# A change to a kernel

A Trainium2 kernel in raw Bass. Each change is traced through the code before it is run; then its result is given, and at the end why.

## The inputs

From the reference program:

~~~python
kernel_name = 'mk_macaron_d2_jaxref_r8_8a33c1'
~~~

The reference program's inputs, by name, type and shape:

~~~text
L0_attn_x: float32 [4, 512, 128]
L0_attn_in_proj_w: float32 [512, 128]
L0_attn_conv_w: float32 [256, 1, 4]
L0_attn_conv_b: float32 [256]
L0_attn_x_proj_w: float32 [33, 256]
L0_attn_dt_proj_w: float32 [256, 1]
L0_attn_dt_proj_b: float32 [256]
L0_attn_A_log: float32 [256, 16]
L0_attn_D: float32 [256]
L0_attn_out_proj_w: float32 [128, 256]
L0_ffn_w1_w: float32 [512, 128]
L0_ffn_w1_s: float32 [512]
L0_ffn_w2_w: float32 [512, 128]
L0_ffn_w2_s: float32 [512]
L0_ffn_h1_w: float32 [512, 512]
L0_ffn_h1_s: float32 [512]
L0_ffn_h2_w: float32 [512, 512]
L0_ffn_h2_s: float32 [512]
L0_ffn_w3_w: float32 [128, 512]
L0_ffn_w3_s: float32 [128]
L1_attn_Wq: float32 [128, 1024]
L1_attn_bq: float32 [1024]
L1_attn_Wkv: float32 [128, 256]
L1_attn_bkv: float32 [256]
L1_attn_Wo: float32 [1024, 128]
L1_ffn_gate_w: float32 [64, 128]
L1_ffn_gate_bias: float32 [64]
L1_ffn_Wg: float32 [64, 88, 128]
L1_ffn_Wu: float32 [64, 88, 128]
L1_ffn_Wd: float32 [64, 128, 88]
L1_ffn_Sg: float32 [176, 128]
L1_ffn_Su: float32 [176, 128]
L1_ffn_Sd: float32 [128, 176]
~~~

## The kernel

This version passes the check below. Parts that the changes do not touch are left out, as marked.

~~~python
from contextlib import ExitStack
import numpy as np
import concourse.bass as bass
from concourse import mybir
P = 128
T = 512
NB = 4
NT = T * NB
HID = 512
HC = HID // P
DS = 16
MC = 2
HEADS = 8
E, I = 64, 88
NG = 8
CH = E * I // P
PAIRS = CH // 2
NTT = NT // P
EPS = 1e-5
NEG = -1e30
GONE = -3e38
F32 = mybir.dt.float32
F32R = mybir.dt.float32r
ACT = mybir.ActivationFunctionType
ALU = mybir.AluOpType
AX = mybir.AxisListType.X
C_W1, C_W2, C_H1, C_H2, C_W3 = 0, 4, 8, 12, 16
C_CONV, C_CB, C_DTW, C_DTB, C_D = 17, 25, 27, 29, 31
C_ALOG, C_BQ, C_BK, C_EPS = 33, 65, 73, 74
NCOL = 75
R_GB, R_BV, NROW = 0, 64, 192
K_ID, K_MASK, K_PE, K_TIE, K_ID64, K_ID32, NCONST = 0, 128, 256, 768, 832, 896, 928
W_G, W_U, W_H1, W_H2, W_3, NW = 0, 512, 1024, 3072, 5120, 5632
M_IN, M_X, M_OUT, NM = 0, 512, 578, 834
A_Q, A_K, A_V, A_O, NA = 0, 1024, 1152, 1280, 2304
S_R, S_G, S_U, NS = 0, 64, 240, 416
def program(nc, d):
    ctx = ExitStack()
    with ctx:
        def keeper(stack):
            return lambda name, shape, dt=F32: stack.enter_context(nc.sbuf_tensor(name, shape, dt))
        def sem(name):
            return ctx.enter_context(nc.semaphore(name))
        sb = keeper(ctx)
        x = sb("x", [P, NT])
        xn_hi = sb("xn_hi", [P, NT], F32R)
        xn_lo = sb("xn_lo", [P, NT], F32R)
        ln_c = sb("ln_c", [P, NT])
        ln_t = sb("ln_t", [P, NT])
        cols = sb("cols", [P, NCOL])
# ... lines 51 to 87 left out
        with ExitStack() as layer:
# ... lines 89 to 111 left out
            with ExitStack() as s:
# ... lines 113 to 119 left out
                p32 = fb("p32", [P, 4, T])
                pt_hi, pt_lo = fb("pt_hi", [P, 3, T], F32R), fb("pt_lo", [P, 3, T], F32R)
                o_hi, o_lo = fb("o_hi", [P, 2, T], F32R), fb("o_lo", [P, 2, T], F32R)
                st = fb("st", [P, 2, 4, 4])
                maskr, idr = fb("maskr", [P, P], F32R), fb("idr", [P, P], F32R)
        ps = ctx.enter_context(nc.psum_tensor("ps", [P, 8, T], F32))
        ident = const[:, K_ID:K_ID + P]
# ... lines 127 to 136 left out
            def __init__(self, sems, base):
                self.sems, self.base = sems, base
            def __getitem__(self, name):
                return self.sems[name]
            def __call__(self, name, n):
                return self.sems[name], self.base[name] + n
        def group(tag, counts, runs):
            sems = {n: sem(f"{tag}_{n}") for n in counts}
            primed.extend(sems.values())
            return [Signals(sems, {n: 1 + k * c for n, c in counts.items()}) for k in range(runs)]
        primed, primed_all = [], sem("primed_all")
        TILES = 2 * NB + CH * NB
        ROUTE_STEPS = 26
        LN = group("ln", dict.fromkeys("mean centred squared var dev inv diag spread normed xn_hi xn_lo".split(), NB), 6)
# ... lines 151 to 156 left out
        M, = group("mix", dict.fromkeys((
            "raw_in w_hi w_lo dt_w sel_set inproj zproj biased conv xc sz xc_hi xc_lo bcdt "
            "bc_hi bc_lo v nabs e ln dt du b_spread c_spread da db h c_copy hc y_sum ylin "
            "gated g_hi g_lo out x_new aexp bc_zero dt_b").split(), 0), 1)
        A, = group("att", dict.fromkeys((
            "mask xb_hi xb_lo kv k32 k_hi k_lo v32 v_hi v_lo qp q32 q_hi q_lo s "
            "mx nmx p inv pn pt pt_hi pt_lo o o_hi o_lo y x_new").split(), 0), 1)
        block = ctx.enter_context(nc.Block())
        def end_phase(eng):
            eng.drain().then_inc(phase_end, 1)
        def start_phase(eng, k):
            eng.wait_ge(phase_end, 4 * k)
        def cut(b):
            return slice(b * T, (b + 1) * T)
        def mm3(pe, out, w_hi, w_lo, x_hi, x_lo, start, stop):
            pe.matmul(out, w_hi, x_hi, start=start, stop=False, skip_group_check=True)
            pe.matmul(out, w_hi, x_lo, start=False, stop=False, skip_group_check=True)
            return pe.matmul(out, w_lo, x_hi, start=False, stop=stop, skip_group_check=True)
        def split_hi(act, hi, full):
            return act.activation(hi, full, ACT.Identity)
        def split_lo(eng, lo, full, hi):
            return eng.tensor_tensor(lo, full, hi.bitcast(F32), ALU.subtract)
        def ln_pe(pe, L):
            def mean(b):
                pe.matmul(ps[:, b, :], mean_w[:, :], x[:, cut(b)], start=True, stop=True).then_inc(L["mean"], 1)
            def var(b):
                pe.wait_ge(*L("squared", b + 1))
                for t in range(4):
                    tt = slice(b * T + t * P, b * T + (t + 1) * P)
                    last = pe.matmul(ps[:, 4 + b, t:t + 1], ln_t[:, tt], mean_w[:, 0:1], start=True, stop=True, skip_group_check=True)
                last.then_inc(L["var"], 1)
            def spread(b):
                pe.wait_ge(*L("diag", b + 1))
                pe.matmul(ps[:, 4 + b, :], mean_w[:, :], ln_t[:, cut(b)], start=True, stop=True).then_inc(L["spread"], 1)
            mean(0)
            mean(1)
# ... lines 193 to 202 left out
        def banks_free(pe, L):
            pe.wait_ge(*L("centred", NB))
            pe.wait_ge(*L("normed", NB))
        def ln_dve(dve, L):
            def centre(b):
                dve.wait_ge(*L("mean", b + 1))
                dve.tensor_tensor(ln_c[:, cut(b)], x[:, cut(b)], ps[:, b, :], ALU.subtract).then_inc(L["centred"], 1)
            def diagonal(b):
                r = rstd[:, 4 * b:4 * b + 4]
                dve.wait_ge(*L("dev", b + 1))
                dve.reciprocal(r, r).then_inc(L["inv"], 1)
                dve.wait_ge(*L("inv", b + 1))
                dve.scalar_tensor_tensor(ln_t[:, cut(b)].rearrange("p (t n) -> p t n", t=4), ident.unsqueeze(1).broadcast_to([P, 4, P]),
                                         float(P), r.unsqueeze(2).broadcast_to([P, 4, P]), ALU.mult, ALU.mult).then_inc(L["diag"], 1)
            def normalise(b):
                dve.wait_ge(*L("spread", b + 1))
                dve.tensor_tensor(ln_c[:, cut(b)], ln_c[:, cut(b)], ps[:, 4 + b, :], ALU.mult).then_inc(L["normed"], 1)
            centre(0)
            centre(1)
# ... lines 222 to 231 left out
        def ln_act(act, L):
            def square(b):
                act.wait_ge(*L("centred", b + 1))
                act.activation(ln_t[:, cut(b)], ln_c[:, cut(b)], ACT.Square).then_inc(L["squared"], 1)
            def deviation(b):
                act.wait_ge(*L("var", b + 1))
                act.activation(rstd[:, 4 * b:4 * b + 4], ps[:, 4 + b, 0:4], ACT.Sqrt, bias=cols[:, C_EPS:C_EPS + 1]).then_inc(L["dev"], 1)
            def high(b):
                act.wait_ge(*L("normed", b + 1))
                split_hi(act, xn_hi[:, cut(b)], ln_c[:, cut(b)]).then_inc(L["xn_hi"], 1)
            square(0)
            square(1)
# ... lines 244 to 299 left out
            def split(i, layer_, o):
                q = 4 * layer_ + o
                dve.tensor_copy(hid_hi[:, layer_, o, :], f_h[:, o, :]).then_inc(S["hid_hi"], 1)
                dve.wait_ge(*S("hid_hi", 12 * i + q + 1))
                split_lo(dve, hid_lo[:, layer_, o, :], f_h[:, o, :], hid_hi[:, layer_, o, :]).then_inc(S["hid_lo"], 1)
# ... lines 305 to 318 left out
                dve.scalar_tensor_tensor(x[:, blk], ps[:, 3, :], w3_half[:, :], x[:, blk], ALU.mult, ALU.add).then_inc(S["x_new"], 1)
# ... lines 320 to 479 left out
                dve.tensor_tensor(x[:, blk], x[:, blk], ps[:, 6, :], ALU.add).then_inc(M["x_new"], 1)
# ... lines 481 to 488 left out
        SHARED = 2 * NB
        PER = 2 * NB
# ... lines 491 to 644 left out
        def moe_dve(dve, S):
# ... lines 646 to 650 left out
            NGT = NTT * NG
# ... lines 652 to 655 left out
            def out_of(tile, lo, n):
                return tile[:, lo:lo + NGT * n].rearrange("p (g k) -> p g k", k=n)
# ... lines 658 to 711 left out
            def gate(t, buf, rows_):
                dve.wait_ge(*S("up", t + 1))
                dve.wait_ge(*S("silu", t + 1))
                if not (isinstance(t, int) and t < 2):
                    dve.wait_ge(*S("weighted", t - 1))
                dve.tensor_tensor(e_p[0:rows_, buf % 2, :], e_s[0:rows_, buf, :], ps[0:rows_, 5, :], ALU.mult).then_inc(S["gated"], 1)
                dve.wait_ge(*S("gated", t + 1))
                if not (isinstance(t, int) and t < 4):
# ... lines 720 to 723 left out
            with dve.Fori(0, PAIRS) as i:
                for j in range(PER):
                    t = PER * i + SHARED + j
                    gate(t, j % 4, P)
                    dve.wait_ge(*S("spread", PER * i + j + 1))
                    dve.tensor_tensor(e_h[:, j % 4, :], e_p[:, j % 2, :], ps[:, 6, :], ALU.mult).then_inc(S["weighted"], 1)
            for b in range(NB):
                dve.wait_ge(*S("down", SHARED + PER * (PAIRS - 1) + NB + b + 1))
                dve.scalar_tensor_tensor(x[:, cut(b)], ps[:, b, :], 0.5, x[:, cut(b)], ALU.mult, ALU.add).then_inc(S["x_new"], 1)
        def moe_load_small(sp, S):
            sp.dma_start(s_raw[:, :], d["l1_small"]).then_inc(S["small_in"], 16)
            sp.dma_start(sd_raw[:, :, :], d["sd"]).then_inc(S["small_in"], 16)
# ... lines 736 to 747 left out
        SCALE = float(P) ** -0.5
        S_AT = {0: (1, 384), 1: (2, 0), 2: (1, 0), 3: (0, 0)}
        PT_AT = {0: (3, 0), 1: (4, 0), 2: (2, 256), 3: (4, 384)}
        def scores_at(r):
            bank, lo = S_AT[r]
            return ps[:, bank, lo:lo + P * (r + 1)]
        S_BANKS = ((3,), (2, 0), (1,))
        PT_UNITS = ((3, 0, T), (4, 0, T), (2, 256, 256))
        PT_PART = {0: (0, 0), 1: (1, 0), 2: (2, 0), 3: (1, 384)}
        def pt_psum(unit):
            bank, lo, n = PT_UNITS[unit]
            return ps[:, bank, lo:lo + n]
        def pt_at(kb):
            bank, lo = PT_AT[kb]
            return ps[:, bank, lo:lo + T - P * kb]
        def att_pe(pe, L):
            def q_proj(i, h):
                pe.wait_ge(*A("q32", 8 * i + h))
                w = slice(A_Q + h * P, A_Q + (h + 1) * P)
                mm3(pe, ps[:, 5, :], ah[:, w], al[:, w], xb_hi[:, :], xb_lo[:, :], True, True).then_inc(A["qp"], 1)
            def score(i, h):
                pe.wait_ge(*A("q_lo", 8 * i + h + 1))
                pe.wait_ge(*A("p", 4 * (8 * i + h)))
                for bank, tiles in enumerate(S_BANKS):
                    if bank == 2:
                        pe.wait_ge(*A("pt_lo", 3 * (8 * i + h)))
                    for r in tiles:
                        n = P * (r + 1)
                        q = slice(r * P, n)
                        out = scores_at(r)
                        pe.matmul(out, q_hi[:, h % 2, q], k_hi[:, 0:n], start=True, stop=False, skip_group_check=True)
                        pe.matmul(out, q_hi[:, h % 2, q], k_lo[:, 0:n], start=False, stop=False, skip_group_check=True)
                        pe.matmul(out, q_lo[:, h % 2, q], k_hi[:, 0:n], start=False, stop=False, skip_group_check=True)
                        last = pe.matmul(out[:, r * P:n], idr[:, :], maskr[:, :], start=False, stop=True, skip_group_check=True)
                    last.then_inc(A["s"], 1)
            def turn(i, h):
                pe.wait_ge(*A("pn", 4 * (8 * i + h) + 4))
                pe.wait_ge(*A("pt_lo", 3 * (8 * i + h)))
                for tiles in ((0,), (1, 3), (2,)):
                    for kb in tiles:
                        for r in range(kb, 4):
                            last = pe.transpose(pt_at(kb)[:, (r - kb) * P:(r - kb + 1) * P], p32[:, r, kb * P:(kb + 1) * P], ident)
                    last.then_inc(A["pt"], 1)
            def values(i, h):
                pe.wait_ge(*A("o_lo", 8 * i + h))
                for kb in range(4):
                    unit, lo = PT_PART[kb]
                    if kb < 3:
                        pe.wait_ge(*A("pt_lo", 3 * (8 * i + h) + kb + 1))
                    n = T - kb * P
                    last = mm3(pe, ps[:, 6, kb * P:T], v_hi[:, kb, :], v_lo[:, kb, :], pt_hi[:, unit, lo:lo + n],
                               pt_lo[:, unit, lo:lo + n], kb == 0, kb == 3)
                last.then_inc(A["o"], 1)
            def out_proj(i, h):
                pe.wait_ge(*A("o_lo", 8 * i + h + 1))
                if h == 0:
                    pe.wait_ge(*A("x_new", i))
                w = slice(A_O + h * P, A_O + (h + 1) * P)
                mm3(pe, ps[:, 7, :], ah[:, w], al[:, w], o_hi[:, h % 2, :], o_lo[:, h % 2, :], h == 0, h == HEADS - 1)\
                    .then_inc(A["y"], 1)
            pe.wait_ge(*A("mask", 2))
            pe.wait_ge(a_lo, 1)
            banks_free(pe, L)
            with pe.Fori(0, NB) as i:
                pe.wait_ge(*A("xb_lo", i + 1))
                pe.wait_ge(*A("q32", 8 * i))
                pe.wait_ge(*A("o_lo", 8 * i))
                w = slice(A_K, A_K + P)
                mm3(pe, ps[:, 5, :], ah[:, w], al[:, w], xb_hi[:, :], xb_lo[:, :], True, True).then_inc(A["kv"], 1)
                w = slice(A_V, A_V + P)
                for t in range(4):
                    tt = slice(t * P, (t + 1) * P)
                    out = ps[:, 6, tt]
                    pe.matmul(out, xb_hi[:, tt], ah[:, w], start=True, stop=False, skip_group_check=True)
                    pe.matmul(out, xb_hi[:, tt], al[:, w], start=False, stop=False, skip_group_check=True)
                    last = pe.matmul(out, xb_lo[:, tt], ah[:, w], start=False, stop=True, skip_group_check=True)
                last.then_inc(A["kv"], 1)
                pe.wait_ge(*A("k32", i + 1))
                q_proj(i, 0)
                pe.wait_ge(*A("k_lo", i + 1))
                pe.wait_ge(*A("v_lo", i + 1))
                score(i, 0)
                for h in range(HEADS):
                    if h + 1 < HEADS:
                        q_proj(i, h + 1)
                    turn(i, h)
                    if h + 1 < HEADS:
                        score(i, h + 1)
                    if h:
                        out_proj(i, h - 1)
                    values(i, h)
                out_proj(i, HEADS - 1)
        def att_act(act):
            with act.Fori(0, NB) as i:
                def q_high(h):
                    act.wait_ge(*A("q32", 8 * i + h + 1))
                    act.wait_ge(*A("s", 3 * (8 * i + (h - 1 if h >= 2 else 0))))
                    split_hi(act, q_hi[:, h % 2, :], q32[:, h % 2, :]).then_inc(A["q_hi"], 1)
                def probs(h):
                    act.wait_ge(*A("nmx", 8 * i + h + 1))
                    act.wait_ge(*A("pt", 3 * (8 * i + h)))
                    for r in (3, 2, 0, 1):
                        act.activation(p32[:, r, 0:P * (r + 1)], scores_at(r), ACT.Exp, scale=SCALE, bias=st[:, h % 2, 1, r:r + 1],
                                       accum_out=st[:, h % 2, 2, r:r + 1]).then_inc(A["p"], 1)
                def o_high(h):
                    act.wait_ge(*A("o", 8 * i + h + 1))
                    act.wait_ge(*A("y", 8 * i + (h - 1 if h >= 2 else 0)))
                    act.activation(o_hi[:, h % 2, :], ps[:, 6, :], ACT.Identity).then_inc(A["o_hi"], 1)
                act.wait_ge(*A("k32", i + 1))
                split_hi(act, k_hi[:, :], kv32[:, 0, :]).then_inc(A["k_hi"], 1)
                act.wait_ge(*A("v32", i + 1))
                act.activation(v_hi[:, :, :].rearrange("p t n -> p (t n)"), kv32[:, 1, :], ACT.Identity).then_inc(A["v_hi"], 1)
                q_high(0)
                probs(0)
                for h in range(HEADS):
                    if h:
                        o_high(h - 1)
                    if h + 1 < HEADS:
                        q_high(h + 1)
                    for unit, (_, _, n) in enumerate(PT_UNITS):
                        act.wait_ge(*A("pt", 3 * (8 * i + h) + unit + 1))
                        act.wait_ge(*A("o", 8 * i + h))
                        act.activation(pt_hi[:, unit, 0:n], pt_psum(unit), ACT.Identity).then_inc(A["pt_hi"], 1)
                    if h + 1 < HEADS:
                        probs(h + 1)
                o_high(HEADS - 1)
        def att_dve(dve, L):
            dve.tensor_copy(idr[:, :], ident).then_inc(A["mask"], 1)
            dve.tensor_copy(maskr[:, :], const[:, K_MASK:K_MASK + P]).then_inc(A["mask"], 1)
            pe_t = const[:, K_PE:K_PE + T]
            with dve.Fori(0, NB) as i:
                blk = bass.ds(i * T, T)
                def q_full(h):
                    dve.wait_ge(*A("qp", 8 * i + h + 1))
                    dve.wait_ge(*A("q_lo", 8 * i + (h - 1 if h >= 2 else 0)))
                    dve.scalar_tensor_tensor(q32[:, h % 2, :], ps[:, 5, :], cols[:, C_BQ + h:C_BQ + h + 1], pe_t,
                                             ALU.add, ALU.add).then_inc(A["q32"], 1)
                def maxima(h):
                    for r in (3, 2, 0, 1):
                        dve.wait_ge(*A("s", 3 * (8 * i + h) + {3: 1, 2: 2, 0: 2, 1: 3}[r]))
                        dve.tensor_reduce(st[:, h % 2, 0, r:r + 1], scores_at(r), AX, ALU.max).then_inc(A["mx"], 1)
                    dve.wait_ge(*A("mx", 4 * (8 * i + h) + 4))
                    dve.tensor_scalar(st[:, h % 2, 1, :], st[:, h % 2, 0, :], -SCALE, None, ALU.mult).then_inc(A["nmx"], 1)
                def o_low(h):
                    dve.wait_ge(*A("o_hi", 8 * i + h + 1))
                    split_lo(dve, o_lo[:, h % 2, :], ps[:, 6, :], o_hi[:, h % 2, :]).then_inc(A["o_lo"], 1)
                dve.wait_ge(*L("xn_lo", NB))
                dve.wait_ge(*A("qp", 8 * i))
                dve.tensor_copy(xb_hi[:, :], xn_hi[:, blk].bitcast(F32)).then_inc(A["xb_hi"], 1)
                dve.wait_ge(*A("xb_hi", i + 1))
                dve.tensor_copy(xb_lo[:, :], xn_lo[:, blk].bitcast(F32)).then_inc(A["xb_lo"], 1)
                dve.wait_ge(*A("kv", 2 * i + 1))
                dve.scalar_tensor_tensor(kv32[:, 0, :], ps[:, 5, :], cols[:, C_BK:C_BK + 1], pe_t, ALU.add, ALU.add).then_inc(A["k32"], 1)
                dve.wait_ge(*A("kv", 2 * i + 2))
                dve.tensor_tensor(kv32[:, 1, :].rearrange("p (t n) -> p t n", t=4), ps[:, 6, :].rearrange("p (t n) -> p t n", t=4),
                                  rows[:, R_BV:R_BV + P].unsqueeze(1).broadcast_to([P, 4, P]), ALU.add).then_inc(A["v32"], 1)
                q_full(0)
                maxima(0)
                for h in range(HEADS):
                    if h:
                        o_low(h - 1)
                    if h + 1 < HEADS:
                        q_full(h + 1)
                    dve.wait_ge(*A("p", 4 * (8 * i + h) + 4))
                    dve.reciprocal(st[:, h % 2, 3, :], st[:, h % 2, 2, :]).then_inc(A["inv"], 1)
                    dve.wait_ge(*A("inv", 8 * i + h + 1))
                    for r in range(4):
                        n = P * (r + 1)
                        dve.tensor_scalar(p32[:, r, 0:n], p32[:, r, 0:n], st[:, h % 2, 3, r:r + 1], None, ALU.mult).then_inc(A["pn"], 1)
                    for unit, (_, _, n) in enumerate(PT_UNITS):
                        dve.wait_ge(*A("pt_hi", 3 * (8 * i + h) + unit + 1))
                        split_lo(dve, pt_lo[:, unit, 0:n], pt_psum(unit), pt_hi[:, unit, 0:n]).then_inc(A["pt_lo"], 1)
                    if h + 1 < HEADS:
                        maxima(h + 1)
                o_low(HEADS - 1)
                dve.wait_ge(*A("y", 8 * i + 8))
                dve.tensor_tensor(x[:, blk], x[:, blk], ps[:, 7, :], ALU.add).then_inc(A["x_new"], 1)
        def att_pool(pool):
            with pool.Fori(0, NB) as i:
                pool.wait_ge(*A("k_hi", i + 1))
                split_lo(pool, k_lo[:, :], kv32[:, 0, :], k_hi[:, :]).then_inc(A["k_lo"], 1)
                pool.wait_ge(*A("v_hi", i + 1))
                split_lo(pool, v_lo[:, :, :].rearrange("p t n -> p (t n)"), kv32[:, 1, :],
                         v_hi[:, :, :].rearrange("p t n -> p (t n)")).then_inc(A["v_lo"], 1)
                for h in range(HEADS):
                    pool.wait_ge(*A("q_hi", 8 * i + h + 1))
                    split_lo(pool, q_lo[:, h % 2, :], q32[:, h % 2, :], q_hi[:, h % 2, :]).then_inc(A["q_lo"], 1)
        FFN_CUTS = (W_G, W_H1, W_H2, NW)
        @block.sync
        def _(sp):
            sp.dma_start(x[:, 0:T], d["x"][:, 0:T]).then_inc(loaded, 16)
            sp.dma_start(x[:, T:NT], d["x"][:, T:NT]).then_inc(loaded, 16)
            sp.dma_start(cols[:, :], d["cols"]).then_inc(loaded, 16)
            for k in range(3):
                w = slice(FFN_CUTS[k], FFN_CUTS[k + 1])
                sp.dma_start(w_raw[:, w], d["ffn"][:, w]).then_inc(ffn_in[k], 16)
            sp.dma_start(const[:, :], d["const"]).then_inc(loaded, 16)
            sp.dma_start(rows[:, :], d["rows"]).then_inc(loaded, 16)
            sp.wait_ge(primed_all, 1)
            start_phase(sp, 1)
            sp.dma_start(m_raw[:, 0:NM], d["mixer"]).then_inc(M["raw_in"], 16)
            start_phase(sp, 3)
            moe_load_small(sp, E1)
            sp.dma_start(a_raw[:, :], d["attn"]).then_inc(a_in, 16)
            moe_load(sp, E1)
            start_phase(sp, 5)
            moe_load_small(sp, E2)
            moe_load(sp, E2)
            start_phase(sp, 6)
            sp.dma_start(d["out"], x[:, :]).then_inc(stored, 16)
            sp.wait_ge(stored, 16)
        @block.tensor
        def _(pe):
            pe.wait_ge(primed_all, 1)
            pe.wait_ge(ones_set, 1)
            pe.wait_ge(loaded, 80)
            ln_pe(pe, LN[0])
            pe.wait_ge(w_split, 4)
            ffn_pe(pe, F1, LN[0])
            end_phase(pe)
            start_phase(pe, 1)
            ln_pe(pe, LN[1])
            mix_pe(pe, LN[1])
            end_phase(pe)
            start_phase(pe, 2)
            ln_pe(pe, LN[2])
            ffn_pe(pe, F2, LN[2])
            end_phase(pe)
            start_phase(pe, 3)
            ln_pe(pe, LN[3])
            moe_pe(pe, E1, LN[3])
            end_phase(pe)
            start_phase(pe, 4)
            ln_pe(pe, LN[4])
            att_pe(pe, LN[4])
            end_phase(pe)
            start_phase(pe, 5)
            ln_pe(pe, LN[5])
            moe_pe(pe, E2, LN[5])
            end_phase(pe)
        @block.scalar
        def _(act):
            act.wait_ge(primed_all, 1)
            act.wait_ge(loaded, 80)
            act.wait_ge(ones_set, 3)
            ln_act(act, LN[0])
            act.wait_ge(ffn_in[2], 16)
            split_hi(act, wh[:, W_H2:NW], w_raw[:, W_H2:NW]).then_inc(w_hi_c, 1)
            ffn_act(act, F1)
            end_phase(act)
            start_phase(act, 1)
            act.wait_ge(*M("raw_in", 16))
            split_hi(act, mh[:, :], m_raw[:, 0:NM]).then_inc(M["w_hi"], 1)
            ln_act(act, LN[1])
            mix_act(act)
            end_phase(act)
            start_phase(act, 2)
            ln_act(act, LN[2])
            ffn_act(act, F2)
            end_phase(act)
            start_phase(act, 3)
            moe_act(act, E1)
            ln_act(act, LN[3])
            act.wait_ge(a_in, 16)
            split_hi(act, ah[:, :], a_raw[:, :]).then_inc(a_hi, 1)
            moe_act_tiles(act, E1)
            end_phase(act)
            start_phase(act, 4)
            ln_act(act, LN[4])
            att_act(act)
            end_phase(act)
            start_phase(act, 5)
            moe_act(act, E2)
            ln_act(act, LN[5])
            moe_act_tiles(act, E2)
            end_phase(act)
        @block.vector
        def _(dve):
            dve.wait_ge(primed_all, 1)
            dve.memset(mean_w[:, :], 1.0 / P).then_inc(ones_set, 1)
            dve.wait_ge(loaded, 80)
            dve.tensor_scalar(w3_half[:, :], cols[:, C_W3:C_W3 + 1], 0.5, None, ALU.mult).then_inc(ones_set, 1)
            dve.memset(cols[:, C_EPS:C_EPS + 1], EPS).then_inc(ones_set, 1)
            dve.wait_ge(ones_set, 3)
            for k in range(2):
                w = slice(FFN_CUTS[k], FFN_CUTS[k + 1])
                dve.wait_ge(ffn_in[k], 16)
                dve.tensor_copy(wh[:, w], w_raw[:, w]).then_inc(w_split, 1)
                dve.wait_ge(w_split, 2 * k + 1)
                split_lo(dve, wl[:, w], w_raw[:, w], wh[:, w]).then_inc(w_split, 1)
            ln_dve(dve, LN[0])
            ffn_dve(dve, F1)
            end_phase(dve)
            start_phase(dve, 1)
            ln_dve(dve, LN[1])
            mix_dve(dve)
            end_phase(dve)
            start_phase(dve, 2)
            ln_dve(dve, LN[2])
            ffn_dve(dve, F2)
            end_phase(dve)
            start_phase(dve, 3)
            ln_dve(dve, LN[3])
            moe_dve(dve, E1)
            end_phase(dve)
            start_phase(dve, 4)
            ln_dve(dve, LN[4])
            att_dve(dve, LN[4])
            end_phase(dve)
            start_phase(dve, 5)
            ln_dve(dve, LN[5])
            moe_dve(dve, E2)
            end_phase(dve)
        @block.gpsimd
        def _(pool):
            for signal in primed:
                pool.sem_inc(signal, 1)
            pool.sem_inc(primed_all, 1)
            ln_pool(pool, LN[0])
            pool.wait_ge(w_hi_c, 1)
            split_lo(pool, wl[:, W_H2:NW], w_raw[:, W_H2:NW], wh[:, W_H2:NW]).then_inc(w_split_c, 1)
            end_phase(pool)
            start_phase(pool, 1)
            pool.memset(bc[4 * DS:P, :].bitcast(F32), 0.0).then_inc(M["bc_zero"], 1)
            pool.wait_ge(*M("bc_zero", 1))
            pool.wait_ge(*M("w_hi", 1))
            split_lo(pool, ml[:, :], m_raw[:, 0:NM], mh[:, :]).then_inc(M["w_lo"], 1)
            ln_pool(pool, LN[1])
            mix_pool(pool)
            end_phase(pool)
            start_phase(pool, 2)
            ln_pool(pool, LN[2])
            end_phase(pool)
            start_phase(pool, 3)
            moe_pool(pool, E1)
            ln_pool(pool, LN[3])
            pool.wait_ge(a_hi, 1)
            split_lo(pool, al[:, :], a_raw[:, :], ah[:, :]).then_inc(a_lo, 1)
            moe_pool_tiles(pool, E1)
            end_phase(pool)
            start_phase(pool, 4)
            ln_pool(pool, LN[4])
            att_pool(pool)
            end_phase(pool)
            start_phase(pool, 5)
            moe_pool(pool, E2)
            ln_pool(pool, LN[5])
            moe_pool_tiles(pool, E2)
            end_phase(pool)
def constants():
    k = np.zeros((P, NCONST), np.float32)
    p = np.arange(P)
    k[:, K_ID:K_ID + P] = np.eye(P)
    k[:, K_MASK:K_MASK + P] = np.where(p[None, :] > p[:, None], NEG, 0.0)
    inv_freq = np.exp(np.float32(-np.log(10000.0)) * np.arange(0, P, 2, dtype=np.float32) / np.float32(P))
    ang = np.arange(T, dtype=np.float32)[:, None] * inv_freq.astype(np.float32)[None, :]
    k[0::2, K_PE:K_PE + T] = np.sin(ang).T
# ... lines 1105 to 1111 left out
def kernel(**a):
# ... lines 1113 to 1116 left out
    def chunks(w):
        return w.reshape(-1, P, w.shape[-1]).transpose(1, 0, 2).reshape(P, -1)
    def column(v):
        return v.reshape(-1, P).T
# ... lines 1121 to 1142 left out
    d = {k[3:]: nc.dram_tensor(k, v.shape, F32, kind="ExternalInput").ap() for k, v in arrays.items()}
    d["out"] = nc.dram_tensor("out", (P, NT), F32, kind="ExternalOutput").ap()
# ... lines 1145 to 1148 left out
~~~

## The check

Each version is built for the chip and then run in the instruction-level simulator with its race detector on. The run must end, and the outputs must be finite and agree with the reference within bounds. A version can fail by a data race, a semaphore race, a deadlock, NaN or inf, wrong values, a read of memory that it has not written, or a refusal by the build. The simulator fills memory that was never written with NaN and refuses most reads of bytes that still belong to an earlier tile.

## Change 1, to the kernel above

~~~diff
--- before.py
+++ after.py
@@ -17,7 +17,7 @@
 PAIRS = CH // 2
 NTT = NT // P
 EPS = 1e-5
-NEG = -1e30
+MASKED = 1e30
 GONE = -3e38
 F32 = mybir.dt.float32
 F32R = mybir.dt.float32r
@@ -120,7 +120,9 @@
                 p32 = fb("p32", [P, 4, T])
                 pt_hi, pt_lo = fb("pt_hi", [P, 3, T], F32R), fb("pt_lo", [P, 3, T], F32R)
                 o_hi, o_lo = fb("o_hi", [P, 2, T], F32R), fb("o_lo", [P, 2, T], F32R)
-                st = fb("st", [P, 2, 4, 4])
+                o32 = fb("o32", [P, T])
+                k_add = fb("k_add", [P, T])
+                st = fb("st", [P, 2, 3, 4])
                 maskr, idr = fb("maskr", [P, P], F32R), fb("idr", [P, P], F32R)
         ps = ctx.enter_context(nc.psum_tensor("ps", [P, 8, T], F32))
         ident = const[:, K_ID:K_ID + P]
@@ -159,8 +161,8 @@
             "bc_hi bc_lo v nabs e ln dt du b_spread c_spread da db h c_copy hc y_sum ylin "
             "gated g_hi g_lo out x_new aexp bc_zero dt_b").split(), 0), 1)
         A, = group("att", dict.fromkeys((
-            "mask xb_hi xb_lo kv k32 k_hi k_lo v32 v_hi v_lo qp q32 q_hi q_lo s "
-            "mx nmx p inv pn pt pt_hi pt_lo o o_hi o_lo y x_new").split(), 0), 1)
+            "mask k_add xb_hi xb_lo kp vp k32 k_hi k_lo v32 v_hi v_lo qp q32 q_hi q_lo s "
+            "min p inv pn pt pt_hi pt_lo o o32 o_hi o_lo y x_new").split(), 0), 1)
         block = ctx.enter_context(nc.Block())
         def end_phase(eng):
             eng.drain().then_inc(phase_end, 1)
@@ -748,55 +750,85 @@
         SCALE = float(P) ** -0.5
         S_AT = {0: (1, 384), 1: (2, 0), 2: (1, 0), 3: (0, 0)}
         PT_AT = {0: (3, 0), 1: (4, 0), 2: (2, 256), 3: (4, 384)}
+        ORDER = (3, 2, 0, 1)
         def scores_at(r):
             bank, lo = S_AT[r]
             return ps[:, bank, lo:lo + P * (r + 1)]
-        S_BANKS = ((3,), (2, 0), (1,))
-        PT_UNITS = ((3, 0, T), (4, 0, T), (2, 256, 256))
+        PT_UNITS = (((2,), 2, 256, 2), ((1, 3), 1, T, 4), ((0,), 0, T, 4))
         PT_PART = {0: (0, 0), 1: (1, 0), 2: (2, 0), 3: (1, 384)}
-        def pt_psum(unit):
-            bank, lo, n = PT_UNITS[unit]
-            return ps[:, bank, lo:lo + n]
         def pt_at(kb):
             bank, lo = PT_AT[kb]
             return ps[:, bank, lo:lo + T - P * kb]
+        def pt_psum(unit):
+            (kb, *_), _, n, _ = PT_UNITS[unit]
+            bank, lo = PT_AT[kb]
+            return ps[:, bank, lo:lo + n]
         def att_pe(pe, L):
-            def q_proj(i, h):
-                pe.wait_ge(*A("q32", 8 * i + h))
+            def k_proj(i, blk, first=False):
+                if not first:
+                    pe.wait_ge(*A("q32", 8 * i - 2))
+                w = slice(A_K, A_K + P)
+                mm3(pe, ps[:, 5, :], ah[:, w], al[:, w], xn_hi[:, blk], xn_lo[:, blk], True, True).then_inc(A["kp"], 1)
+            def v_proj(i, x_hi, x_lo, first=False):
+                if not first:
+                    pe.wait_ge(*A("xb_lo", i))
+                    pe.wait_ge(*A("p", 32 * i - 3))
+                w = slice(A_V, A_V + P)
+                for t in range(4):
+                    tt = slice(t * P, (t + 1) * P)
+                    out = ps[:, 0, tt]
+                    pe.matmul(out, x_hi[:, tt], ah[:, w], start=True, stop=False, skip_group_check=True)
+                    pe.matmul(out, x_hi[:, tt], al[:, w], start=False, stop=False, skip_group_check=True)
+                    last = pe.matmul(out, x_lo[:, tt], ah[:, w], start=False, stop=True, skip_group_check=True)
+                last.then_inc(A["vp"], 1)
+            def q_proj(i, blk, h):
+                if h == 0:
+                    pe.wait_ge(*A("k32", i + 1))
+                else:
+                    pe.wait_ge(*A("q32", 8 * i + h))
                 w = slice(A_Q + h * P, A_Q + (h + 1) * P)
-                mm3(pe, ps[:, 5, :], ah[:, w], al[:, w], xb_hi[:, :], xb_lo[:, :], True, True).then_inc(A["qp"], 1)
-            def score(i, h):
-                pe.wait_ge(*A("q_lo", 8 * i + h + 1))
-                pe.wait_ge(*A("p", 4 * (8 * i + h)))
-                for bank, tiles in enumerate(S_BANKS):
-                    if bank == 2:
-                        pe.wait_ge(*A("pt_lo", 3 * (8 * i + h)))
-                    for r in tiles:
-                        n = P * (r + 1)
-                        q = slice(r * P, n)
-                        out = scores_at(r)
-                        pe.matmul(out, q_hi[:, h % 2, q], k_hi[:, 0:n], start=True, stop=False, skip_group_check=True)
-                        pe.matmul(out, q_hi[:, h % 2, q], k_lo[:, 0:n], start=False, stop=False, skip_group_check=True)
-                        pe.matmul(out, q_lo[:, h % 2, q], k_hi[:, 0:n], start=False, stop=False, skip_group_check=True)
-                        last = pe.matmul(out[:, r * P:n], idr[:, :], maskr[:, :], start=False, stop=True, skip_group_check=True)
-                    last.then_inc(A["s"], 1)
+                mm3(pe, ps[:, 5, :], ah[:, w], al[:, w], xn_hi[:, blk], xn_lo[:, blk], True, True).then_inc(A["qp"], 1)
+            def score(i, h, first=False):
+                g = 8 * i + h
+                if h == 0:
+                    pe.wait_ge(*A("k_lo", i + 1))
+                    pe.wait_ge(*A("v32", i + 1))
+                pe.wait_ge(*A("q_lo", g + 1))
+                for k, r in enumerate(ORDER):
+                    if not first and r != 0:
+                        pe.wait_ge(*A("p", 4 * g - 4 + {3: 1, 2: 3, 1: 4}[r]))
+                        if r == 1:
+                            pe.wait_ge(*A("pt_lo", 3 * g - 2))
+                    n = P * (r + 1)
+                    q = slice(r * P, n)
+                    out = scores_at(r)
+                    pe.matmul(out, q_hi[:, h % 2, q], k_hi[:, 0:n], start=True, stop=False, skip_group_check=True)
+                    pe.matmul(out, q_hi[:, h % 2, q], k_lo[:, 0:n], start=False, stop=False, skip_group_check=True)
+                    pe.matmul(out, q_lo[:, h % 2, q], k_hi[:, 0:n], start=False, stop=False, skip_group_check=True)
+                    last = pe.matmul(out[:, r * P:n], idr[:, :], maskr[:, :], start=False, stop=True, skip_group_check=True)
+                    if r != 2:
+                        last.then_inc(A["s"], 1)
             def turn(i, h):
-                pe.wait_ge(*A("pn", 4 * (8 * i + h) + 4))
-                pe.wait_ge(*A("pt_lo", 3 * (8 * i + h)))
-                for tiles in ((0,), (1, 3), (2,)):
+                g = 8 * i + h
+                pe.wait_ge(*A("p", 4 * g + 4))
+                pe.wait_ge(*A("pt_lo", 3 * g))
+                for tiles, _, _, need in PT_UNITS:
+                    pe.wait_ge(*A("pn", 4 * g + need))
                     for kb in tiles:
                         for r in range(kb, 4):
                             last = pe.transpose(pt_at(kb)[:, (r - kb) * P:(r - kb + 1) * P], p32[:, r, kb * P:(kb + 1) * P], ident)
                     last.then_inc(A["pt"], 1)
             def values(i, h):
-                pe.wait_ge(*A("o_lo", 8 * i + h))
+                g = 8 * i + h
+                if h == 0:
+                    pe.wait_ge(*A("v_lo", i + 1))
+                pe.wait_ge(*A("o32", g))
+                pe.wait_ge(*A("pt_lo", 3 * g + 3))
                 for kb in range(4):
-                    unit, lo = PT_PART[kb]
-                    if kb < 3:
-                        pe.wait_ge(*A("pt_lo", 3 * (8 * i + h) + kb + 1))
+                    part, lo = PT_PART[kb]
                     n = T - kb * P
-                    last = mm3(pe, ps[:, 6, kb * P:T], v_hi[:, kb, :], v_lo[:, kb, :], pt_hi[:, unit, lo:lo + n],
-                               pt_lo[:, unit, lo:lo + n], kb == 0, kb == 3)
+                    last = mm3(pe, ps[:, 6, kb * P:T], v_hi[:, kb, :], v_lo[:, kb, :], pt_hi[:, part, lo:lo + n],
+                               pt_lo[:, part, lo:lo + n], kb == 0, kb == 3)
                 last.then_inc(A["o"], 1)
             def out_proj(i, h):
                 pe.wait_ge(*A("o_lo", 8 * i + h + 1))
@@ -805,133 +837,202 @@
                 w = slice(A_O + h * P, A_O + (h + 1) * P)
                 mm3(pe, ps[:, 7, :], ah[:, w], al[:, w], o_hi[:, h % 2, :], o_lo[:, h % 2, :], h == 0, h == HEADS - 1)\
                     .then_inc(A["y"], 1)
+            def heads(i, last):
+                blk, following = bass.ds(i * T, T), bass.ds((i + 1) * T, T)
+                for h in range(HEADS):
+                    if h:
+                        score(i, h)
+                        values(i, h - 1)
+                    if h < HEADS - 2:
+                        q_proj(i, blk, h + 2)
+                    elif h == HEADS - 2 and not last:
+                        k_proj(i + 1, following)
+                    elif not last:
+                        q_proj(i + 1, following, 0)
+                    if h >= 2:
+                        out_proj(i, h - 2)
+                    turn(i, h)
+                if not last:
+                    v_proj(i + 1, xb_hi, xb_lo)
+                out_proj(i, HEADS - 2)
+                values(i, HEADS - 1)
+                if not last:
+                    q_proj(i + 1, following, 1)
+                    score(i + 1, 0)
+                out_proj(i, HEADS - 1)
             pe.wait_ge(*A("mask", 2))
             pe.wait_ge(a_lo, 1)
             banks_free(pe, L)
-            with pe.Fori(0, NB) as i:
-                pe.wait_ge(*A("xb_lo", i + 1))
-                pe.wait_ge(*A("q32", 8 * i))
-                pe.wait_ge(*A("o_lo", 8 * i))
-                w = slice(A_K, A_K + P)
-                mm3(pe, ps[:, 5, :], ah[:, w], al[:, w], xb_hi[:, :], xb_lo[:, :], True, True).then_inc(A["kv"], 1)
-                w = slice(A_V, A_V + P)
-                for t in range(4):
-                    tt = slice(t * P, (t + 1) * P)
-                    out = ps[:, 6, tt]
-                    pe.matmul(out, xb_hi[:, tt], ah[:, w], start=True, stop=False, skip_group_check=True)
-                    pe.matmul(out, xb_hi[:, tt], al[:, w], start=False, stop=False, skip_group_check=True)
-                    last = pe.matmul(out, xb_lo[:, tt], ah[:, w], start=False, stop=True, skip_group_check=True)
-                last.then_inc(A["kv"], 1)
-                pe.wait_ge(*A("k32", i + 1))
-                q_proj(i, 0)
-                pe.wait_ge(*A("k_lo", i + 1))
-                pe.wait_ge(*A("v_lo", i + 1))
-                score(i, 0)
-                for h in range(HEADS):
-                    if h + 1 < HEADS:
-                        q_proj(i, h + 1)
-                    turn(i, h)
-                    if h + 1 < HEADS:
-                        score(i, h + 1)
-                    if h:
-                        out_proj(i, h - 1)
-                    values(i, h)
-                out_proj(i, HEADS - 1)
+            pe.wait_ge(*L("xn_lo", NB))
+            k_proj(0, cut(0), True)
+            v_proj(0, xn_hi[:, 0:T], xn_lo[:, 0:T], True)
+            q_proj(0, cut(0), 0)
+            q_proj(0, cut(0), 1)
+            score(0, 0, True)
+            with pe.Fori(0, NB - 1) as i:
+                heads(i, False)
+            heads(NB - 1, True)
         def att_act(act):
-            with act.Fori(0, NB) as i:
-                def q_high(h):
-                    act.wait_ge(*A("q32", 8 * i + h + 1))
-                    act.wait_ge(*A("s", 3 * (8 * i + (h - 1 if h >= 2 else 0))))
-                    split_hi(act, q_hi[:, h % 2, :], q32[:, h % 2, :]).then_inc(A["q_hi"], 1)
-                def probs(h):
-                    act.wait_ge(*A("nmx", 8 * i + h + 1))
-                    act.wait_ge(*A("pt", 3 * (8 * i + h)))
-                    for r in (3, 2, 0, 1):
-                        act.activation(p32[:, r, 0:P * (r + 1)], scores_at(r), ACT.Exp, scale=SCALE, bias=st[:, h % 2, 1, r:r + 1],
-                                       accum_out=st[:, h % 2, 2, r:r + 1]).then_inc(A["p"], 1)
-                def o_high(h):
-                    act.wait_ge(*A("o", 8 * i + h + 1))
-                    act.wait_ge(*A("y", 8 * i + (h - 1 if h >= 2 else 0)))
-                    act.activation(o_hi[:, h % 2, :], ps[:, 6, :], ACT.Identity).then_inc(A["o_hi"], 1)
+            def k_high(i):
                 act.wait_ge(*A("k32", i + 1))
+                act.wait_ge(*A("s", 24 * i))
                 split_hi(act, k_hi[:, :], kv32[:, 0, :]).then_inc(A["k_hi"], 1)
+            def v_high(i):
                 act.wait_ge(*A("v32", i + 1))
+                act.wait_ge(*A("o", 8 * i))
                 act.activation(v_hi[:, :, :].rearrange("p t n -> p (t n)"), kv32[:, 1, :], ACT.Identity).then_inc(A["v_hi"], 1)
-                q_high(0)
-                probs(0)
+            def q_high(i, h, first=False):
+                g = 8 * i + h
+                act.wait_ge(*A("q32", g + 1))
+                if not first:
+                    act.wait_ge(*A("s", 3 * g - 3))
+                split_hi(act, q_hi[:, h % 2, :], q32[:, h % 2, :]).then_inc(A["q_hi"], 1)
+            def probs(i, h):
+                g = 8 * i + h
+                act.wait_ge(*A("pt", 3 * g))
+                for k, r in enumerate(ORDER):
+                    act.wait_ge(*A("min", 4 * g + k + 1))
+                    act.activation(p32[:, r, 0:P * (r + 1)], scores_at(r), ACT.Exp, scale=-1.0, bias=st[:, h % 2, 0, r:r + 1],
+                                   accum_out=st[:, h % 2, 1, r:r + 1]).then_inc(A["p"], 1)
+            def output(i, h):
+                g = 8 * i + h
+                act.wait_ge(*A("o", g + 1))
+                act.wait_ge(*A("o_lo", g))
+                act.activation(o32[:, :], ps[:, 6, :], ACT.Identity).then_inc(A["o32"], 1)
+                act.wait_ge(*A("o32", g + 1))
+                act.wait_ge(*A("y", max(g - 1, 0) if isinstance(g, int) else (g - 1 if h else g)))
+                split_hi(act, o_hi[:, h % 2, :], o32[:, :]).then_inc(A["o_hi"], 1)
+            def heads(i, last):
                 for h in range(HEADS):
                     if h:
-                        o_high(h - 1)
-                    if h + 1 < HEADS:
-                        q_high(h + 1)
-                    for unit, (_, _, n) in enumerate(PT_UNITS):
+                        probs(i, h)
+                        output(i, h - 1)
+                    if h < HEADS - 2:
+                        q_high(i, h + 2)
+                    elif h == HEADS - 1 and not last:
+                        k_high(i + 1)
+                        q_high(i + 1, 0)
+                    for unit, (_, part, n, _) in enumerate(PT_UNITS):
                         act.wait_ge(*A("pt", 3 * (8 * i + h) + unit + 1))
                         act.wait_ge(*A("o", 8 * i + h))
-                        act.activation(pt_hi[:, unit, 0:n], pt_psum(unit), ACT.Identity).then_inc(A["pt_hi"], 1)
-                    if h + 1 < HEADS:
-                        probs(h + 1)
-                o_high(HEADS - 1)
+                        act.activation(pt_hi[:, part, 0:n], pt_psum(unit), ACT.Identity).then_inc(A["pt_hi"], 1)
+                output(i, HEADS - 1)
+                if not last:
+                    v_high(i + 1)
+                    q_high(i + 1, 1)
+                    probs(i + 1, 0)
+            k_high(0)
+            q_high(0, 0, True)
+            v_high(0)
+            q_high(0, 1, True)
+            probs(0, 0)
+            with act.Fori(0, NB - 1) as i:
+                heads(i, False)
+            heads(NB - 1, True)
         def att_dve(dve, L):
             dve.tensor_copy(idr[:, :], ident).then_inc(A["mask"], 1)
             dve.tensor_copy(maskr[:, :], const[:, K_MASK:K_MASK + P]).then_inc(A["mask"], 1)
             pe_t = const[:, K_PE:K_PE + T]
-            with dve.Fori(0, NB) as i:
-                blk = bass.ds(i * T, T)
-                def q_full(h):
-                    dve.wait_ge(*A("qp", 8 * i + h + 1))
-                    dve.wait_ge(*A("q_lo", 8 * i + (h - 1 if h >= 2 else 0)))
-                    dve.scalar_tensor_tensor(q32[:, h % 2, :], ps[:, 5, :], cols[:, C_BQ + h:C_BQ + h + 1], pe_t,
-                                             ALU.add, ALU.add).then_inc(A["q32"], 1)
-                def maxima(h):
-                    for r in (3, 2, 0, 1):
-                        dve.wait_ge(*A("s", 3 * (8 * i + h) + {3: 1, 2: 2, 0: 2, 1: 3}[r]))
-                        dve.tensor_reduce(st[:, h % 2, 0, r:r + 1], scores_at(r), AX, ALU.max).then_inc(A["mx"], 1)
-                    dve.wait_ge(*A("mx", 4 * (8 * i + h) + 4))
-                    dve.tensor_scalar(st[:, h % 2, 1, :], st[:, h % 2, 0, :], -SCALE, None, ALU.mult).then_inc(A["nmx"], 1)
-                def o_low(h):
-                    dve.wait_ge(*A("o_hi", 8 * i + h + 1))
-                    split_lo(dve, o_lo[:, h % 2, :], ps[:, 6, :], o_hi[:, h % 2, :]).then_inc(A["o_lo"], 1)
-                dve.wait_ge(*L("xn_lo", NB))
-                dve.wait_ge(*A("qp", 8 * i))
-                dve.tensor_copy(xb_hi[:, :], xn_hi[:, blk].bitcast(F32)).then_inc(A["xb_hi"], 1)
-                dve.wait_ge(*A("xb_hi", i + 1))
-                dve.tensor_copy(xb_lo[:, :], xn_lo[:, blk].bitcast(F32)).then_inc(A["xb_lo"], 1)
-                dve.wait_ge(*A("kv", 2 * i + 1))
-                dve.scalar_tensor_tensor(kv32[:, 0, :], ps[:, 5, :], cols[:, C_BK:C_BK + 1], pe_t, ALU.add, ALU.add).then_inc(A["k32"], 1)
-                dve.wait_ge(*A("kv", 2 * i + 2))
-                dve.tensor_tensor(kv32[:, 1, :].rearrange("p (t n) -> p t n", t=4), ps[:, 6, :].rearrange("p (t n) -> p t n", t=4),
+            dve.tensor_scalar(k_add[:, :], pe_t, cols[:, C_BK:C_BK + 1], -SCALE, ALU.add, ALU.mult).then_inc(A["k_add"], 1)
+            dve.wait_ge(*A("k_add", 1))
+            def k_full(i):
+                dve.wait_ge(*A("kp", i + 1))
+                dve.wait_ge(*A("k_lo", i))
+                dve.scalar_tensor_tensor(kv32[:, 0, :], ps[:, 5, :], -SCALE, k_add[:, :], ALU.mult, ALU.add).then_inc(A["k32"], 1)
+            def v_full(i):
+                dve.wait_ge(*A("vp", i + 1))
+                dve.wait_ge(*A("v_lo", i))
+                dve.tensor_tensor(kv32[:, 1, :].rearrange("p (t n) -> p t n", t=4), ps[:, 0, :].rearrange("p (t n) -> p t n", t=4),
                                   rows[:, R_BV:R_BV + P].unsqueeze(1).broadcast_to([P, 4, P]), ALU.add).then_inc(A["v32"], 1)
-                q_full(0)
-                maxima(0)
+            def q_full(i, h, first=False):
+                g = 8 * i + h
+                dve.wait_ge(*A("qp", g + 1))
+                if not first:
+                    dve.wait_ge(*A("q_lo", g - 1))
+                dve.scalar_tensor_tensor(q32[:, h % 2, :], ps[:, 5, :], cols[:, C_BQ + h:C_BQ + h + 1], pe_t,
+                                         ALU.add, ALU.add).then_inc(A["q32"], 1)
+            def minima(i, h):
+                for r in ORDER:
+                    dve.wait_ge(*A("s", 3 * (8 * i + h) + {3: 1, 2: 2, 0: 2, 1: 3}[r]))
+                    dve.tensor_reduce(st[:, h % 2, 0, r:r + 1], scores_at(r), AX, ALU.min).then_inc(A["min"], 1)
+            def normalise(i, h):
+                g = 8 * i + h
+                for half, tiles in enumerate(((3, 2), (0, 1))):
+                    lo = min(tiles)
+                    dve.wait_ge(*A("p", 4 * g + 2 * half + 2))
+                    dve.reciprocal(st[:, h % 2, 2, lo:lo + 2], st[:, h % 2, 1, lo:lo + 2]).then_inc(A["inv"], 1)
+                    dve.wait_ge(*A("inv", 2 * g + half + 1))
+                    for r in tiles:
+                        n = P * (r + 1)
+                        dve.tensor_scalar(p32[:, r, 0:n], p32[:, r, 0:n], st[:, h % 2, 2, r:r + 1], None, ALU.mult).then_inc(A["pn"], 1)
+            def heads(i, last):
+                blk = bass.ds(i * T, T) if not last else cut(i)
                 for h in range(HEADS):
                     if h:
-                        o_low(h - 1)
-                    if h + 1 < HEADS:
-                        q_full(h + 1)
-                    dve.wait_ge(*A("p", 4 * (8 * i + h) + 4))
-                    dve.reciprocal(st[:, h % 2, 3, :], st[:, h % 2, 2, :]).then_inc(A["inv"], 1)
-                    dve.wait_ge(*A("inv", 8 * i + h + 1))
-                    for r in range(4):
-                        n = P * (r + 1)
-                        dve.tensor_scalar(p32[:, r, 0:n], p32[:, r, 0:n], st[:, h % 2, 3, r:r + 1], None, ALU.mult).then_inc(A["pn"], 1)
-                    for unit, (_, _, n) in enumerate(PT_UNITS):
+                        minima(i, h)
+                    normalise(i, h)
+                    if h < HEADS - 2:
+                        q_full(i, h + 2)
+                    elif h == HEADS - 2 and not last:
+                        k_full(i + 1)
+                    elif not last:
+                        q_full(i + 1, 0)
+                    for unit, (_, part, n, _) in enumerate(PT_UNITS):
                         dve.wait_ge(*A("pt_hi", 3 * (8 * i + h) + unit + 1))
-                        split_lo(dve, pt_lo[:, unit, 0:n], pt_psum(unit), pt_hi[:, unit, 0:n]).then_inc(A["pt_lo"], 1)
-                    if h + 1 < HEADS:
-                        maxima(h + 1)
-                o_low(HEADS - 1)
+                        split_lo(dve, pt_lo[:, part, 0:n], pt_psum(unit), pt_hi[:, part, 0:n]).then_inc(A["pt_lo"], 1)
+                if not last:
+                    v_full(i + 1)
+                    q_full(i + 1, 1)
+                    minima(i + 1, 0)
                 dve.wait_ge(*A("y", 8 * i + 8))
                 dve.tensor_tensor(x[:, blk], x[:, blk], ps[:, 7, :], ALU.add).then_inc(A["x_new"], 1)
+            k_full(0)
+            q_full(0, 0, True)
+            v_full(0)
+            q_full(0, 1, True)
+            minima(0, 0)
+            with dve.Fori(0, NB - 1) as i:
+                heads(i, False)
+            heads(NB - 1, True)
         def att_pool(pool):
-            with pool.Fori(0, NB) as i:
+            def k_low(i):
                 pool.wait_ge(*A("k_hi", i + 1))
                 split_lo(pool, k_lo[:, :], kv32[:, 0, :], k_hi[:, :]).then_inc(A["k_lo"], 1)
+            def v_low(i):
                 pool.wait_ge(*A("v_hi", i + 1))
                 split_lo(pool, v_lo[:, :, :].rearrange("p t n -> p (t n)"), kv32[:, 1, :],
                          v_hi[:, :, :].rearrange("p t n -> p (t n)")).then_inc(A["v_lo"], 1)
+            def q_low(i, h):
+                pool.wait_ge(*A("q_hi", 8 * i + h + 1))
+                split_lo(pool, q_lo[:, h % 2, :], q32[:, h % 2, :], q_hi[:, h % 2, :]).then_inc(A["q_lo"], 1)
+            def o_low(i, h):
+                pool.wait_ge(*A("o_hi", 8 * i + h + 1))
+                split_lo(pool, o_lo[:, h % 2, :], o32[:, :], o_hi[:, h % 2, :]).then_inc(A["o_lo"], 1)
+            def heads(i, last):
                 for h in range(HEADS):
-                    pool.wait_ge(*A("q_hi", 8 * i + h + 1))
-                    split_lo(pool, q_lo[:, h % 2, :], q32[:, h % 2, :], q_hi[:, h % 2, :]).then_inc(A["q_lo"], 1)
+                    if h:
+                        o_low(i, h - 1)
+                    if h < HEADS - 2:
+                        q_low(i, h + 2)
+                    elif h == HEADS - 1 and not last:
+                        k_low(i + 1)
+                        q_low(i + 1, 0)
+                    if h == 1 and not last:
+                        pool.wait_ge(*A("vp", i + 1))
+                        pool.tensor_copy(xb_hi[:, :], xn_hi[:, bass.ds((i + 1) * T, T)].bitcast(F32)).then_inc(A["xb_hi"], 1)
+                    if h == 3 and not last:
+                        pool.tensor_copy(xb_lo[:, :], xn_lo[:, bass.ds((i + 1) * T, T)].bitcast(F32)).then_inc(A["xb_lo"], 1)
+                o_low(i, HEADS - 1)
+                if not last:
+                    v_low(i + 1)
+                    q_low(i + 1, 1)
+            k_low(0)
+            q_low(0, 0)
+            v_low(0)
+            q_low(0, 1)
+            with pool.Fori(0, NB - 1) as i:
+                heads(i, False)
+            heads(NB - 1, True)
         FFN_CUTS = (W_G, W_H1, W_H2, NW)
         @block.sync
         def _(sp):
@@ -1098,7 +1199,7 @@
     k = np.zeros((P, NCONST), np.float32)
     p = np.arange(P)
     k[:, K_ID:K_ID + P] = np.eye(P)
-    k[:, K_MASK:K_MASK + P] = np.where(p[None, :] > p[:, None], NEG, 0.0)
+    k[:, K_MASK:K_MASK + P] = np.where(p[None, :] > p[:, None], MASKED, 0.0)
     inv_freq = np.exp(np.float32(-np.log(10000.0)) * np.arange(0, P, 2, dtype=np.float32) / np.float32(P))
     ang = np.arange(T, dtype=np.float32)[:, None] * inv_freq.astype(np.float32)[None, :]
     k[0::2, K_PE:K_PE + T] = np.sin(ang).T
~~~

### Trace

1. Hunks in order.
- `NEG` becomes `MASKED = 1e30`.
- `o32` and `k_add` (each [P, T]) are added; `st` shrinks to [P, 2, 3, 4].
- Semaphores `k_add kp vp min o32` replace `kv mx nmx`.
- `ORDER` is added and `PT_UNITS` is redefined.
- PE is re-pipelined: the V projection moves from bank 6 to bank 0, and K/Q read `xn_hi/xn_lo` directly.
- ACT, DVE and Pool are rebuilt with a prologue, `Fori(0, NB - 1)` and a peeled last block. `o_low` and the `xb` copies move to Pool.
- The mask constant changes sign.
All semaphores of the `att` group keep base 1, primed by Pool.

2. Sign. K becomes `ps * -SCALE + k_add`, with `k_add = (pe + bk) * -SCALE`, so scores are negated and scaled. The mask adds +1e30, the row minimum m is taken, and `scale=-1.0, bias=m` gives exp(m − s). Masked entries go to exp(−1e30) = 0. `k_add` is followed by `dve.wait_ge(*A("k_add", 1))` before its read. The values match the old formula.

3. First trip. PE issues k_proj(0), v_proj(0), q_proj(0), q_proj(1), score(0), after `pe.wait_ge(*L("xn_lo", NB))`, which replaces DVE's old wait. q_proj(0) waits k32 ≥ 1 and q_proj(1) waits q32 ≥ 1, so bank 5 is read before each rewrite. score(0) waits k_lo 1, v32 1, q_lo 1. DVE runs k, q0, v, q1, minima; ACT runs k, q0, v, q1, probs; Pool runs k, q0, v, q1. The orders agree and nothing cycles.

4. Bank 5 at the block boundary. At h=5 PE writes head 7's q; at h=6, `k_proj(i + 1, following)` waits only q32 ≥ 8(i+1)−2 = 8i+6, whereas head 7's read makes 8i+8. Can K overwrite head 7's q? Before k_proj, PE runs values(i,5), which waits pt_lo ≥ 3(8i+5)+3. Those DVE writes wait for pt_hi of head 5. ACT issues these pt_hi only after `q_high(i, 7)`, which waits q32 ≥ 8i+8. The chain q32 → ACT → pt_hi → pt_lo → PE therefore orders the read before the overwrite; the weak count is redundant. Next, q_proj(i+1,0) waits k32 i+2, and q_proj(i+1,1) waits q32 8i+9.

5. Scores. For g ≥ 1, r=3 (bank 0) waits p 4g−3; r=2 (bank 1) waits p 4g−1, which covers previous r=3, 2, 0, so r=0 in the same bank needs none. r=1 (bank 2) waits p 4g and pt_lo 3g−2, which is unit 0 of the previous head, the unit in bank 2. DVE's counts 1, 2, 2, 3 match the three increments. turn's unit 0 writes bank 2 only after p 4g+4. Needs 2, 4, 4 fit normalise's order 3, 2, 0, 1, since kb=2 reads only r=2 and 3.

6. Bank 1 during minima. ACT's exp of r=2 starts at min ≥ 4g+2, while DVE may be reducing r=0 at columns 384 to 511 of that bank. The Trainium skill's PSUM page says two engines reading one bank × quadrant at once collide on silicon. These are two reads of disjoint columns, with no writer able to enter: the next PE write to bank 1 needs p 4g+3. No byte has an unordered write. Whether the simulator counts such a read pair as a bank conflict is not shown in the printed code. This stays as a risk rather than being closed.

7. V through bank 0. v_proj(i+1) waits xb_lo i+1 and p 32(i+1)−3: head 7's r=3 exp, the last bank-0 read. score(i+1,0) waits v32 before refilling bank 0. `v_full` waits v_lo i+1 before rewriting kv32, and `v_high` waits o 8(i+1), so all values of the block have finished.

8. xb copies on Pool. The overwrite waits vp ≥ i+1, so v_proj(i) has finished; vp also follows PE's xn_lo wait, which orders the sources. Nobody waits on xb_hi, only on xb_lo, issued two heads later. Does xb_lo's increment cover xb_hi? The GPSIMD page says a core starts its share of N+1 after finishing its share of N, and completion needs all eight cores' writes landed. xb_lo complete therefore means every core finished xb_hi. A detector that ignores queue order could object, a smaller risk.

9. Output path. values(g) rewrites bank 6 after o32 ≥ g. ACT rewrites o32 after o_lo ≥ g, Pool's read; its own split read precedes o_lo through o_hi. o_hi's slot was read by out_proj(g−2): y ≥ g−1, and for h=0 in the loop y ≥ 8i, stricter. out_proj(i−1,7) comes before heads(i), so that wait is satisfiable. Pool reads o32 in SBUF, never PSUM, so its operands are legal.

10. Other reuse. q_hi waits s 3g−3, the scores of g−2; q32 waits q_lo g−1, Pool's read of g−2. k_hi waits s 24(i+1), score(i,7), issued before ACT's k_high at h=7. p32 is rewritten after pt 3g. st's minima slot is rewritten two heads later, after normalise waited for p. pt_hi waits o ≥ g. pt_lo follows pt_hi.

11. Boundary deadlock. PE: v_proj, out_proj(6), values(7), q_proj(i+1,1), score(i+1,0), out_proj(7). values(7) needs pt_lo of head 7; ACT reaches those pt_hi after k_high and q_high(i+1,0), supplied by PE at h=6 and h=7 and DVE's k_full and q_full before its pt_lo loop. out_proj(7) needs Pool's o_low(7), after ACT output(7). DVE's x update waits y 8i+8 after minima(i+1,0), whose scores precede out_proj(7). out_proj(i+1,0) waits x_new i+1 at h=2. The last block skips all lookahead, and its x slice is `cut(3)`. No cycle.

12. Space grows by under 4 KiB per partition; the total cannot be formed. Other uses of `NEG` in unseen lines are not guessed at.

13. Weighing: every write of shared bytes is ordered. The riskiest overwritten access is K into bank 5, closed by q_high's q32 wait through pt_hi and pt_lo. The bank-1 read pair and unawaited xb_hi remain as lesser risks of a race report. The forecast is a pass.

Verdict before the run: it passes the check (chance of passing: 64 in 100).

### Result

The version failed with a data race.

~~~text
PsumBankConflict: PSUM bank conflict (core 0): Activation READ(ps) and the earlier DVE READ(ps) both use PSUM bank 1, partitions 0-31, and nothing orders them: the earlier instruction is DVE instruction #1107 and engine Activation is only synchronized with DVE instructions through #1106.
Prior Instruction I-6177 : DVE TensorReduce wait:S[att_s]>=3 out=[dt.float32@st_set:[[24, 128], [1, 1]]] in=[dt.float32@ps_set+896:[[4096, 128], [1, 128]]] op=AluOpType.min axis=AxisListType.X  update:S[att_min]++1
Current Instruction I-4082 : ACT Activation wait:S[att_min]>=3 out=[dt.float32@p32_set+1024:[[2048, 128], [1, 384]], dt.float32@st_set+6:[[24, 128], [1, 1]]] in=[dt.float32@ps_set+512:[[4096, 128], [1, 384]], dt.float32@st_set+2:[[24, 128], [1, 1]], -1, 0] func=ActivationFunctionType.Exp  update:S[att_p]++1
~~~

## Trying a fix

Step 6 found it: in `probs` the activation for r=2 (I-4082, `att_min` >= 3 with base 1) is ordered only through #1106. The `tensor_reduce` of r=0 (I-6177, #1107) is the third `min` increment and reads bank 1 too. The repair has to delay the r=2 exp until count 4g + 3.

~~~diff
--- before.py
+++ after.py
@@ -892,5 +892,5 @@
                 act.wait_ge(*A("pt", 3 * g))
                 for k, r in enumerate(ORDER):
-                    act.wait_ge(*A("min", 4 * g + k + 1))
+                    act.wait_ge(*A("min", 4 * g + {3: 1, 2: 3, 0: 3, 1: 4}[r]))
                     act.activation(p32[:, r, 0:P * (r + 1)], scores_at(r), ACT.Exp, scale=-1.0, bias=st[:, h % 2, 0, r:r + 1],
                                    accum_out=st[:, h % 2, 1, r:r + 1]).then_inc(A["p"], 1)
~~~

Both DVE reads of bank 1 now precede the r=2 activation, and r=0 keeps its count. The r=0 reduction needs only the second `s` increment, which waits for no `p` of its own head, so no cycle arises. Banks 0 and 2 to 7 recount as ordered between engines. No space is added. What remains is a fault after the first head that this early stop hid: the unawaited `xb_hi`, bank 5 at the block boundary, or the values. Chance of passing: 82 in 100.

The patched version passed the check.

The run confirms that the r=2 exponential needed the r=0 reduce finished first; it does not test the patched version on a chip. The patch cures the fault. It gives up the overlap of those two bank-1 reads and keeps the per-tile waits of r=3, r=0 and r=1. No other printed place needs the same mend. The forecast's `xb_hi` worry did not show in this run.

## Why change 1 failed

The rule is that two engines need an order for every pair of accesses to one PSUM bank in the same 32-partition quadrant, reads against reads included. The message states it, and the Trainium skill's PSUM page gives it by bank and quadrant. Before the change ACT waited for `nmx`, which DVE issued only after all four `mx` increments of the head.

That page measured ScalarE and VectorE reads overlapping there: they raised `PSUM_COLLISION` and mostly returned wrong data. A run on a chip could raise that error and give wrong scores if the two overlap (not run).

The trace in hindsight. Step 6 found the exact pair, the exact wait and the PSUM page's rule, then set it aside: "These are two reads of disjoint columns, with no writer able to enter", and "No byte has an unordered write". That tests for a byte race, while the rule it had just cited is by bank and quadrant and includes reads. The printed check does not say how its race detector counts banks, so the page's rule was the best evidence at hand and pointed to a failure.

Step 13 then ranked by overwritten bytes and reduced the pair to a lesser risk. The other risk, the unawaited `xb_hi`, is untouched by the repair and stands in the patched version, which passed. The counts of steps 4, 5 and 7 hold.

To carry over. When a wait for all of a producer's reductions is split into one wait per tile, list which tiles share a PSUM bank and a 32-partition quadrant, and require an order between any two engines there, reads against reads and disjoint columns included.
